# A change to a kernel

A Trainium2 kernel in raw Bass. Each change is traced through the code before it is run; then its result is given, and at the end why.

## The inputs

From the reference program:

~~~python
kernel_name = 'mk_flamingo_gated_d2_seqx_r4_4ac92a'
~~~

The reference program's inputs, by name, type and shape:

~~~text
x: float32 [8, 256, 256]
ctx_1024: float32 [8, 120, 256]
mask_Bx1xS2_bk0: bool [8, 1, 120]
mask_SxS2_fk0: float32 [256, 120]
mask_BxS2_bf0: bool [8, 120]
g_xattn: float32 [2]
g_ffn: float32 [2]
L0_xattn_Wq: float32 [256, 256]
L0_xattn_bq: float32 [256]
L0_xattn_Wk: float32 [256, 256]
L0_xattn_bk: float32 [256]
L0_xattn_Wv: float32 [256, 256]
L0_xattn_bv: float32 [256]
L0_xattn_Wo: float32 [256, 256]
L0_xattn_bo: float32 [256]
L0_ffn_Wq: float32 [16, 64, 256]
L0_ffn_Wk: float32 [16, 64, 256]
L0_ffn_Wv: float32 [8, 64, 256]
L0_ffn_Ws: float32 [16, 8, 256]
L0_ffn_Wd: float32 [16, 8, 256]
L0_ffn_Wo: float32 [8, 256, 64]
L1_xattn_W_q: float32 [256, 256]
L1_xattn_b_q: float32 [256]
L1_xattn_W_k: float32 [256, 256]
L1_xattn_b_k: float32 [256]
L1_xattn_W_v: float32 [256, 256]
L1_xattn_b_v: float32 [256]
L1_xattn_W_o: float32 [256, 256]
L1_xattn_b_o: float32 [256]
L1_ffn_Wg: float32 [256, 12]
L1_ffn_Wup: float32 [12, 256, 1024]
L1_ffn_bup: float32 [12, 1024]
L1_ffn_Wdown: float32 [12, 1024, 256]
L1_ffn_bdown: float32 [12, 256]
~~~

## The kernel

This version passes the check below. Parts that the changes do not touch are left out, as marked.

~~~python
from contextlib import ExitStack
import numpy as np
import concourse.bass as bass
from concourse import mybir
from concourse.alu_op_type import AluOpType as ALU
ACT = mybir.ActivationFunctionType
AX_X = mybir.AxisListType.X
F32 = mybir.dt.float32
F16 = mybir.dt.float16
I32 = mybir.dt.int32
U8 = mybir.dt.uint8
P = 128
# ... lines 13 to 20 left out
SK = 120
H = 16
DK = D // H
DH = 64
E0 = 8
# ... lines 26 to 28 left out
TPB = SQ // P
C = D // P
class Chain:
    def __init__(self, eng, sem, per=0, turn=0):
        self.eng, self.sem, self.base, self.per, self.n = eng, sem, turn * per, per, 0
# ... lines 34 to 41 left out
def bcast(ap, n):
    return ap.unsqueeze(2).to_broadcast([ap.shape[0], ap.shape[1], n])
# ... lines 44 to 52 left out
def rsqrt_all(dve, chain, s):
    chain(dve.tensor_scalar(s.var[:], s.mv[:, :, 1], EPS, None, ALU.add))
    chain(dve.tensor_scalar(s.nt[:].bitcast(I32), s.var[:].bitcast(I32), 1, None, ALU.logical_shift_right))
    chain(dve.tensor_scalar(s.rstd[:].bitcast(I32), s.nt[:].bitcast(I32), -1.0, RSQRT_SEED, ALU.mult, ALU.add))
    for _ in range(NEWTON_STEPS):
        chain(dve.tensor_tensor(s.nt[:], s.rstd[:], s.rstd[:], ALU.mult))
        chain(dve.scalar_tensor_tensor(s.nt[:], s.nt[:], -0.5, s.var[:], ALU.mult, ALU.mult))
        chain(dve.scalar_tensor_tensor(s.rstd[:], s.nt[:], 1.5, s.rstd[:], ALU.add, ALU.mult))
# ... lines 61 to 71 left out
def setup_stage(nc, a, s):
    with ExitStack() as ctx:
        sb = lambda name, shape, dt=F32: ctx.enter_context(nc.sbuf_tensor(name, shape, dt))
        sem = lambda name: ctx.enter_context(nc.semaphore(name))
# ... lines 76 to 80 left out
        rawo = sb("rawo", [P, C, E0, DH])
# ... lines 82 to 221 left out
def has_next(b):
    return within(b, 0, B - 1)
# ... lines 224 to 230 left out
def xattn_stage(nc, a, s, layer):
    t = f"x{layer}_"
    w = (s.w0, s.w1)[layer]
    with ExitStack() as ctx:
        sb = lambda name, shape, dt=F32: ctx.enter_context(nc.sbuf_tensor(t + name, shape, dt))
        sem = lambda name: ctx.enter_context(nc.semaphore(t + name))
# ... lines 237 to 249 left out
        add = two("add", [P, TPB, SK])
# ... lines 251 to 307 left out
        def _(pool):
# ... lines 309 to 313 left out
            with pool.Fori(0, B) as b:
                for u in range(XA_UNITS):
                    n = XA_UNITS * b + u
                    pool.wait_ge(s_max, 2 + n + 1)
                    pool.tensor_tensor(sc[u % 2][:], sc[u % 2][:], bcast(mx[u % 2][:], SK),
                                       ALU.subtract).then_inc(shifted, 1)
        @block.scalar
        def _(act):
            act.sem_inc(p_ready, 2)
            def evacuate(b, par, j):
                act.wait_ge(front_ready, XA_FRONT * b + j + 1)
                if j == XN_T:
                    if within(b, 1):
                        act.wait_ge(pv_done, 2 + XA_UNITS * (b - 1))
                    ins = act.activation(xt[par][:, 0].rearrange("p c q -> p (c q)"), front, ACT.Copy, scale=SPLIT)
                elif j == CTX_T:
                    ins = act.activation(ct[par][:, 0].rearrange("p c k -> p (c k)"), front[:, 0:C * SK], ACT.Copy, scale=SPLIT)
                else:
                    dst, n, col = (qf[par], SQ, 4 * layer) if j == Q_T else (kf[par], SK, 4 * layer + 2)
                    for m in range(C):
                        ins = act.activation(dst[:, m, :], front[:, m * n:(m + 1) * n], ACT.Identity,
                                             bias=s.bqk[:, col + m:col + m + 1], scale=1.0 / SPLIT)
                ins.then_inc(act_front, 1)
# ... lines 337 to 350 left out
            for j in XA_ACT:
                evacuate(0, 0, j)
            def slot(b, half, par):
                for u in range(XA_UNITS):
                    earlier(b, par, u, 1, pt_part)
                    if has_next(b) and u - 1 in XA_ACT:
                        evacuate(b + 1, 1 - par, u - 1)
# ... lines 358 to 365 left out
        def _(pe):
# ... lines 367 to 369 left out
            def project(b, half, par, j):
                pe.wait_ge(front_done, XA_FRONT * b + j + 1)
                if j == XN_T:
                    pe.wait_ge(xn_ready, b + 1)
                    for c in range(C):
                        for ti in range(TPB):
                            last = pe.transpose(front[:, c * SQ + ti * P:c * SQ + (ti + 1) * P],
                                                xn[par][:, ti, c * P:(c + 1) * P], s.ident[:])
                elif j == CTX_T:
                    pe.wait_ge(loaded[par], 32 * (half + 1))
                    for c in range(C):
                        last = pe.transpose(front[:, c * SK:(c + 1) * SK], c_in[par][:, c * P:(c + 1) * P],
                                            s.ident[0:SK, 0:SK])
                elif j == V_:
                    last = matmul3(pe, front[0:SK, 0:D], [(pair(ct[par], c, 0, SK), pair(w[2], c, 0, D)) for c in range(C)])
                else:
                    wj, src, n = (w[0], xt[par], SQ) if j == Q_T else (w[1], ct[par], SK)
                    for m in range(C):
                        last = matmul3(pe, front[:, m * n:(m + 1) * n],
                                       [(pair(wj, c, m * P, P), pair(src, c, 0, n)) for c in range(C)])
                last.then_inc(front_ready, 1)
# ... lines 391 to 426 left out
            for j in range(XA_FRONT):
                project(0, 0, 0, j)
# ... lines 429 to 431 left out
            def slot(b, half, par):
                for u in range(XA_UNITS):
                    if within(b, 0) and u + 2 < XA_UNITS:
                        score(b, par, u + 2)
                    elif has_next(b) and u + 2 >= XA_UNITS:
# ... lines 437 to 440 left out
                    if has_next(b) and u < XA_FRONT:
                        project(b + 1, half + par, 1 - par, u)
# ... lines 443 to 454 left out
        def _(dve):
# ... lines 456 to 469 left out
            def masks(half, par, chain):
                dve.wait_ge(loaded[par], 32 * (half + 1))
                chain(dve.tensor_copy(mf[par][:], m_in[par][:]))
                if layer == 0:
                    for ti in range(TPB):
                        chain(dve.tensor_scalar(add[par][:, ti, :], mf[par][:], MASKED, None, ALU.mult))
                else:
                    chain(dve.tensor_scalar(keep[par][:], mf[par][:], -1.0, 1.0, ALU.mult, ALU.add))
                    for ti in range(TPB):
                        chain(dve.scalar_tensor_tensor(add[par][:, ti, :], mf[par][:], NEG, s.causal[:, ti, :],
                                                       ALU.mult, ALU.add))
            def find_live(par, chain):
                if layer == 0:
                    chain(dve.tensor_reduce(live[par][:], mf[par][:], AX_X, ALU.min))
                    chain(dve.tensor_scalar(live[par][:], live[par][:], -1.0, 1.0, ALU.mult, ALU.add))
            def evacuate(b, par, j, chain):
                if j in XA_ACT:
                    dve.wait_ge(act_front, len(XA_ACT) * b + XA_ACT.index(j) + 1)
                if j == XN_T:
                    dve.scalar_tensor_tensor(xt[par][:, 1].rearrange("p c q -> p (c q)"), front, SPLIT,
                                             xt[par][:, 0].rearrange("p c q -> p (c q)"),
                                             ALU.mult, ALU.subtract).then_inc(front_done, 1)
                elif j == CTX_T:
                    dve.scalar_tensor_tensor(ct[par][:, 1].rearrange("p c k -> p (c k)"), front[:, 0:C * SK], SPLIT,
                                             ct[par][:, 0].rearrange("p c k -> p (c k)"),
                                             ALU.mult, ALU.subtract).then_inc(front_done, 1)
                    dve.sem_inc(load_free, 1)
                elif j == Q_T:
                    chain(dve.tensor_copy(qt[par][:, 0], qf[par][:]))
                    dve.tensor_tensor(qt[par][:, 1], qf[par][:], qt[par][:, 0], ALU.subtract).then_inc(front_done, 1)
                elif j == K_T:
                    if layer == 1:
                        chain(dve.tensor_tensor(kf[par][:], kf[par][:], bcast_mid(keep[par][:], C), ALU.mult))
                    chain(dve.tensor_copy(ks[par][:, 0], kf[par][:]))
                    dve.tensor_tensor(ks[par][:, 1], kf[par][:], ks[par][:, 0], ALU.subtract).then_inc(front_done, 1)
                    dve.wait_ge(front_done, XA_FRONT_CREDIT + XA_FRONT * b + K_T + 1)
                    for h in range(8):
                        ins = dve.tensor_scalar(km[par][:].rearrange("p l m h k -> p (l m) h k")[:, :, h, :],
                                                ks[par][:].rearrange("p l m k -> p (l m) k"),
                                                s.head_of[:, h:h + 1], None, ALU.mult)
                    ins.then_inc(km_ready, 1)
                else:
                    dve.wait_ge(front_ready, XA_FRONT * b + V_ + 1)
                    chain(dve.scalar_tensor_tensor(vf[par][:], front[0:SK, 0:D], 1.0 / SPLIT, s.bv[0:SK, layer, :],
                                                   ALU.mult, ALU.add))
                    v = vf[par][:].rearrange("k (h d) -> k h d", h=H)
                    chain(dve.tensor_copy(va[par][:, 0, :, 0:DK], v))
                    dve.tensor_tensor(va[par][:, 1, :, 0:DK], v, va[par][:, 0, :, 0:DK], ALU.subtract).then_inc(front_done, 1)
            def soft(b, par, u, chain):
# ... lines 519 to 521 left out
                chain(dve.scalar_tensor_tensor(sc[u % 2][:], S(u), UNSPLIT / DK ** 0.5,
                                               bcast_mid(add[par][:, u // 4, :], HG), ALU.mult, ALU.add))
                dve.tensor_reduce(mx[u % 2][:], sc[u % 2][:], AX_X, ALU.max).then_inc(s_max, 1)
# ... lines 525 to 529 left out
            def normalise(b, par, ti, chain):
# ... lines 531 to 534 left out
                dve.tensor_tensor(cn[:, ti, :].rearrange("p (h d) -> p h d", h=H), O(ti)[:, :, 0:DK],
                                  bcast(rs[:, ti, :], DK), ALU.mult).then_inc(o_done, 1)
# ... lines 537 to 540 left out
            def update(b, ti, chain):
                j = BACK * b + 2 * ti + 1
                dve.wait_ge(back_ready, j + 1)
                dve.scalar_tensor_tensor(s.xs[:].unsqueeze(1), back[:, 0:D].unsqueeze(1), s.tgu[:, layer:layer + 1],
                                         s.x[:, bass.ds(TPB * b + ti, 1), :], ALU.mult, ALU.add).then_inc(back_done, 1)
                dve.wait_ge(back_done, BACK + j + 1)
                chain(dve.tensor_tensor(s.xs[:], s.xs[:], s.bo[:, layer, :], ALU.add))
# ... lines 548 to 552 left out
            for j in range(XA_FRONT):
                evacuate(0, 0, j, chain)
            def slot(b, half, par):
# ... lines 556 to 558 left out
                for u in range(XA_UNITS):
                    if within(b, 0):
                        soft(b, par, u, core_chain)
                    if u == 0 and has_next(b):
# ... lines 563 to 581 left out
                    if has_next(b) and 1 <= u <= XA_FRONT:
                        evacuate(b + 1, 1 - par, u - 1, front_chain)
                if has_next(b):
# ... lines 585 to 592 left out
F_XN, F_GATES, F_V, F_Q, F_K = 0, 1, 2, 4, 8
FF_FRONT = 12
FF_FRONT_CREDIT = 1
PARTS = TPB * E0
RING_PARTS = 4
# ... lines 598 to 601 left out
def v_number(slot, n):
    if isinstance(slot, int) and slot <= 0:
        return PARTS * (slot + 1) + n
    return 2 * PARTS * slot + E0 + n
def z_number(slot, n):
    if isinstance(slot, int) and slot >= B - 1:
        return 2 * PARTS * (B - 1) + PARTS * (slot - B + 1) + n
    return 2 * PARTS * slot + n + (PARTS if n >= E0 else 0)
def ffn_stage(nc, a, s):
    t = "f_"
    with ExitStack() as ctx:
        sb = lambda name, shape, dt=F32: ctx.enter_context(nc.sbuf_tensor(t + name, shape, dt))
        sem = lambda name: ctx.enter_context(nc.semaphore(t + name))
        two = lambda name, shape, dt=F32: [sb(f"{name}{i}", shape, dt) for i in range(2)]
        xn = two("xn", [P, TPB, D])
        xt = two("xt", [P, 2, C, SQ], F16)
        qt = two("qt", [P, 2, H // 2, SQ], F16)
        kz = [sb(f"kz{i}", [P, 2, H, SQ], F16) for i in range(2)]
        g = sb("g", [P, TPB * GATES, E0])
        work, hit = sb("work", [P, TPB * GATES, E0]), sb("hit", [P, TPB * GATES, E0])
        sel = two("sel", [P, TPB, 2, H, E0])
        top = sb("top", [P, 3, TPB * GATES])
        mix = sb("mix", [P, TPB, H, E0])
        pv = sb("pv", [P, TPB, E0, DH])
        parts = [sb(f"part{i}", [P, H, DH]) for i in range(RING_PARTS)]
        vf = sb("vf", [P, H, DH])
        vh = two("vh", [P, 2, TPB, H, DH + 1], F16)
        mx, nb = two("mx", [P, TPB]), two("nb", [P, TPB])
        pr = two("pr", [P, TPB, SQ])
        pt = two("pt", [P, 2, TPB, TPB, P], F16)
        rs = two("rs", [P, 2 * TPB])
        at = two("at", [P, TPB, H, DH])
        selz = sb("selz", [P, TPB, H, E0])
        z = sb("z", [P, TPB, E0, DH])
        zt = sb("zt", [P, TPB, 2, E0 // 2, P], F16)
        ps = ctx.enter_context(nc.psum_tensor(t + "ps", [P, 8, 512], F32))
        front, back = ps[:, 0, :], ps[:, 1, :]
        S = lambda h: ps[:, 2 + h % 2, :].rearrange("p (t k) -> p t k", t=TPB)
        PT = lambda h: ps[:, 4 + h % 2, :]
        O = lambda h: ps[:, 6 + (h // 2) % 2, 0:4 * (DH + 1)].rearrange("p (h t d) -> p h t d", h=2, t=TPB)
        xn_ready = sem("xn_ready")
        front_ready = sem("front_ready")
        act_front = sem("act_front")
        front_done = sem("front_done")
# ... lines 646 to 652 stand in the diff
        v_done = sem("v_done")
        at_ready = sem("at_ready")
        z_ready = sem("z_ready")
        s_ready = sem("s_ready")
        s_max = sem("s_max")
        p_ready = sem("p_ready")
        pt_ready = sem("pt_ready")
        pt_hi = sem("pt_hi")
        pt_done = sem("pt_done")
        pv_done = sem("pv_done")
        o_done = sem("o_done")
        back_ready = sem("back_ready")
        act_back = sem("act_back")
        back_done = sem("back_done")
        zeroed = sem("zeroed")
        front_step, core_step, norm_step, back_step = (
            sem("front_step"), sem("core_step"), sem("norm_step"), sem("back_step"))
        block = ctx.enter_context(nc.Block())
        def earlier(b, par, h, lag, do):
            if h >= lag and within(b, 0):
                do(b, par, h - lag)
            elif h < lag and within(b, 1, B + 1):
                do(b - 1, 1 - par, h - lag + H)
        @block.gpsimd
        def _(pool):
            chain = Chain(pool, zeroed)
            for par in range(2):
                chain(pool.memset(vh[par][:, 0, :, :, DH:DH + 1], 1.0))
                chain(pool.memset(vh[par][:, 1, :, :, DH:DH + 1], 0.0))
                chain(pool.memset(kz[par][:].rearrange("p l h k -> p (l h k)").bitcast(F32), 0.0))
            def v_part(slot, n):
                number = v_number(slot, n)
                pool.wait_ge(part_used, number + 1)
                ti, e = n // E0, n % E0
                pool.tensor_tensor(parts[n % RING_PARTS][:], bcast_mid(pv[:, ti, e, :], H), bcast(mix[:, ti, :, e], DH),
                                   ALU.mult).then_inc(part_ready, 1)
            def z_part(slot, par, n):
                number = z_number(slot, n)
# ... lines 691 to 699 stand in the diff
            projected(0)
            for n in range(PARTS):
                v_part(-1, n)
            def slot(b, half, par):
                if within(b, 1, B + 1):
                    pool.wait_ge(selz_ready, b)
                    pool.wait_ge(at_ready, b)
                    for n in range(E0):
                        z_part(b, 1 - par, n)
                if has_next(b):
                    projected(b + 1)
                    for n in range(PARTS):
                        v_part(b, n)
                if within(b, 1, B + 1):
                    for n in range(E0, PARTS):
                        z_part(b, 1 - par, n)
            run_slots(pool, slot, 1)
        @block.scalar
        def _(act):
            act.sem_inc(p_ready, 2)
            def pt_part(b, par, h):
                act.wait_ge(pt_ready, 2 + H * b + h + 1)
                act.wait_ge(pv_done, H * b + h + 1)
                act.activation(pt[h % 2][:, 0].rearrange("p c t q -> p (c t q)"), PT(h), ACT.Copy,
                               scale=SPLIT).then_inc(pt_hi, 1)
            def evacuate(b, par, j):
                act.wait_ge(front_ready, FF_FRONT * b + j + 1)
                if j == F_XN:
                    if within(b, 1):
                        act.wait_ge(pv_done, 2 + H * (b - 1))
                    ins = act.activation(xt[par][:, 0].rearrange("p c q -> p (c q)"), front, ACT.Copy, scale=SPLIT)
                elif j == F_GATES:
                    act.activation(g[:].rearrange("p a e -> p (a e)"), front, ACT.Copy, scale=UNSPLIT)
                    ins = act.activation(mix[:], front.rearrange("p (t v h e) -> p t v h e", t=TPB, v=2, h=H)[:, :, 0],
                                         ACT.Exp, scale=-UNSPLIT)
                elif j < F_Q:
                    ins = act.activation(pv[:, j - F_V].rearrange("p e d -> p (e d)"), front, ACT.Copy, scale=UNSPLIT)
                elif j < F_K:
                    r = j - F_Q
                    ins = act.activation(qt[par][:, 0, 2 * r:2 * r + 2, :].rearrange("p m q -> p (m q)"), front,
                                         ACT.Copy, scale=1.0 / SPLIT)
                else:
                    r = j - F_K
                    for odd in range(2):
                        rows = slice(DH * odd, DH * odd + DH)
                        ins = act.activation(kz[par][rows, 0, 4 * r + odd:4 * r + 4:2, :],
                                             front[rows, :].rearrange("p (m k) -> p m k", m=2), ACT.Copy, scale=1.0 / SPLIT)
                ins.then_inc(act_front, 1)
            def v_part(b, par, ti):
                act.wait_ge(v_sum, TPB * b + ti + 1)
                act.activation(vh[par][:, 0, ti, :, 0:DH], vf[:], ACT.Copy).then_inc(v_hi, 1)
            def exps(b, h):
# ... lines 752 to 754 left out
                for ti in range(TPB):
                    ins = act.activation(pr[h % 2][:, ti, :], S(h)[:, ti, :], ACT.Exp, bias=nb[h % 2][:, ti:ti + 1],
                                         scale=UNSPLIT / DH ** 0.5)
# ... lines 758 to 763 left out
            for j in range(FF_FRONT):
                evacuate(0, 0, j)
            for ti in range(TPB):
                v_part(0, 0, ti)
            def slot(b, half, par):
                for h in range(H):
                    earlier(b, par, h, 1, pt_part)
                    if has_next(b):
                        if 0 <= h - 1 < FF_FRONT:
                            evacuate(b + 1, 1 - par, h - 1)
                        for ti in range(TPB):
                            if h == V_SUMMED[ti] + 1:
                                v_part(b + 1, 1 - par, ti)
# ... lines 777 to 784 left out
        def _(pe):
# ... lines 786 to 788 left out
            def score(b, par, h):
                if h == 0:
                    pe.wait_ge(front_done, FF_FRONT_CREDIT + FF_FRONT * (b + 1))
# ... lines 792 to 815 left out
                last.then_inc(pv_done, 1)
            def project(b, par, j):
                pe.wait_ge(front_done, FF_FRONT * b + j + 1)
                if j == F_XN:
                    pe.wait_ge(xn_ready, b + 1)
                    for c in range(C):
                        for ti in range(TPB):
                            last = pe.transpose(front[:, c * SQ + ti * P:c * SQ + (ti + 1) * P],
                                                xn[par][:, ti, c * P:(c + 1) * P], s.ident[:])
                elif j == F_GATES:
                    for ti in range(TPB):
                        last = matmul3(pe, front[:, ti * 256:(ti + 1) * 256],
                                       [(pair(xt[par], c, ti * P, P), pair(s.fg, c, 0, 2 * H * E0)) for c in range(C)])
                elif j < F_Q:
                    ti = j - F_V
                    last = matmul3(pe, front, [(pair(xt[par], c, ti * P, P), pair(s.fv, c, 0, E0 * DH)) for c in range(C)])
                else:
                    w, r = (s.fq, j - F_Q) if j < F_K else (s.fk, j - F_K)
                    for m in range(2):
                        last = matmul3(pe, front[:, m * SQ:(m + 1) * SQ],
                                       [(pair(w, c, (2 * r + m) * P, P), pair(xt[par], c, 0, SQ)) for c in range(C)])
                last.then_inc(front_ready, 1)
            def back_transposes(b, ti):
                pe.wait_ge(back_done, BACK + BACK * b + 2 * ti)
                pe.wait_ge(z_ready, TPB * b + ti + 1)
                for ec in range(E0 // 2):
                    last = pe.transpose(back[:, ec * P:(ec + 1) * P],
                                        z[:, ti, 2 * ec:2 * ec + 2, :].rearrange("p e d -> p (e d)"), s.ident[:])
                last.then_inc(back_ready, 1)
            def back_product(b, ti):
                pe.wait_ge(back_done, BACK + BACK * b + 2 * ti + 1)
                matmul3(pe, back[:, 0:D],
                        [(tuple(zt[:, ti, hl, ec, :] for hl in range(2)), tuple(s.fo[:, hl, ec, :] for hl in range(2)))
                         for ec in range(E0 // 2)]).then_inc(back_ready, 1)
            for j in range(FF_FRONT):
                project(0, 0, j)
            score(0, 0, 0)
            score(0, 0, 1)
            def slot(b, half, par):
                for h in range(H):
                    earlier(b, par, h, LAG, times_v)
                    if within(b, 0):
                        transposes(b, h)
                    if within(b, 0) and h + 2 < H:
                        score(b, par, h + 2)
                    elif has_next(b) and h + 2 >= H:
                        score(b + 1, 1 - par, h + 2 - H)
                    if has_next(b) and h < FF_FRONT:
                        project(b + 1, 1 - par, h)
                    if within(b, 2, B + 2):
                        if h == 0:
                            back_transposes(b - 2, 1)
                        if h == 1:
                            back_product(b - 2, 1)
                    if within(b, 1, B + 1):
                        if h == 7:
                            back_transposes(b - 1, 0)
                        if h == 8:
                            back_product(b - 1, 0)
            run_slots(pe, slot, 2)
        @block.vector
        def _(dve):
            dve.sem_inc(front_done, FF_FRONT_CREDIT)
            dve.sem_inc(part_used, RING_PARTS)
            dve.sem_inc(pt_done, 2)
            dve.sem_inc(o_done, 2)
            dve.sem_inc(back_done, BACK)
            def gate_choice(par, part, chain):
                chosen = sel[par][:].rearrange("p t v h e -> p (t v h) e")
                src = g if part < 2 else work
                if part % 2 == 0:
                    chain(dve.tensor_reduce(top[:, 0, :], src[:], AX_X, ALU.max))
                    chain(dve.tensor_tensor(hit[:], src[:], bcast(top[:, 0, :], E0), ALU.is_equal))
                    chain(dve.tensor_tensor(hit[:], hit[:], bcast_mid(s.rank[:, E1 - E0:E1], TPB * GATES), ALU.mult))
                elif part == 1:
                    chain(dve.tensor_reduce(top[:, 1, :], hit[:], AX_X, ALU.max))
                    chain(dve.tensor_tensor(chosen, hit[:], bcast(top[:, 1, :], E0), ALU.is_equal))
                    chain(dve.scalar_tensor_tensor(work[:], chosen, MASKED, g[:], ALU.mult, ALU.add))
                else:
                    chain(dve.tensor_reduce(top[:, 1, :], hit[:], AX_X, ALU.max))
                    chain(dve.tensor_tensor(hit[:], hit[:], bcast(top[:, 1, :], E0), ALU.is_equal))
                    chain(dve.tensor_tensor(chosen, chosen, hit[:], ALU.add))
            def sigmoids(chain):
                chain(dve.tensor_scalar(mix[:], mix[:], 1.0, None, ALU.add))
                chain(dve.reciprocal(mix[:], mix[:]))
            def gate_weights(par):
                dve.scalar_tensor_tensor(mix[:], mix[:], SPLIT, sel[par][:, :, 0], ALU.mult, ALU.mult).then_inc(gates_ready, 1)
            def evacuate(b, par, j):
                dve.wait_ge(act_front, FF_FRONT * b + j + 1)
                if F_XN < j < F_Q:
                    dve.sem_inc(front_done, 1)
                    return
                if j == F_XN:
                    ins = dve.scalar_tensor_tensor(xt[par][:, 1].rearrange("p c q -> p (c q)"), front, SPLIT,
                                                   xt[par][:, 0].rearrange("p c q -> p (c q)"), ALU.mult, ALU.subtract)
                elif j < F_K:
                    m = slice(2 * (j - F_Q), 2 * (j - F_Q) + 2)
                    ins = dve.scalar_tensor_tensor(qt[par][:, 1, m, :].rearrange("p m q -> p (m q)"), front, 1.0 / SPLIT,
                                                   qt[par][:, 0, m, :].rearrange("p m q -> p (m q)"), ALU.mult, ALU.subtract)
                else:
                    for odd in range(2):
                        rows = slice(DH * odd, DH * odd + DH)
                        hs = slice(4 * (j - F_K) + odd, 4 * (j - F_K) + 4, 2)
                        ins = dve.scalar_tensor_tensor(kz[par][rows, 1, hs, :],
                                                       front[rows, :].rearrange("p (m k) -> p m k", m=2),
                                                       1.0 / SPLIT, kz[par][rows, 0, hs, :], ALU.mult, ALU.subtract)
                ins.then_inc(front_done, 1)
            def normalised_x(b, par):
                for ti in range(TPB):
                    tile = bass.ds(TPB * b + ti, 1)
                    ins = dve.tensor_scalar(xn[par][:, ti, :], s.x[:, tile, :], s.mv[:, tile, 0], s.rstd[:, tile],
                                            ALU.subtract, ALU.mult)
                ins.then_inc(xn_ready, 1)
            def v_part(slot, n):
                ti, e, number = n // E0, n % E0, v_number(slot, n)
                if e == 0:
                    return
                if n == E0 + 1:
                    dve.wait_ge(v_hi, TPB * (slot + 1) + 1)
                    dve.wait_ge(v_done, TPB * (slot + 1) + 1)
                dve.wait_ge(part_ready, number + 1)
                part = parts[n % RING_PARTS]
                if e == 1:
                    dve.tensor_tensor(vf[:], parts[0][:], part[:], ALU.add).then_inc(part_used, 2)
                else:
                    dve.tensor_tensor(vf[:], vf[:], part[:], ALU.add).then_inc(part_used, 1)
                dve.wait_ge(part_used, RING_PARTS + number + 1)
                if e == E0 - 1:
                    dve.sem_inc(v_sum, 1)
            def v_lo(b, par, ti):
                dve.wait_ge(v_hi, TPB * b + ti + 1)
                dve.tensor_tensor(vh[par][:, 1, ti, :, 0:DH], vf[:], vh[par][:, 0, ti, :, 0:DH],
                                  ALU.subtract).then_inc(v_done, 1)
# ... lines 949 to 955 stand in the diff
                    dve.sem_inc(z_ready, 1)
            def maxima(b, h, chain):
                dve.wait_ge(s_ready, H * b + h + 1)
                dve.wait_ge(p_ready, H * b + h + 1)
                chain(dve.tensor_reduce(mx[h % 2][:], S(h), AX_X, ALU.max))
                dve.tensor_scalar(nb[h % 2][:], mx[h % 2][:], -UNSPLIT / DH ** 0.5, None, ALU.mult).then_inc(s_max, 1)
            def pt_part(b, par, h):
                dve.wait_ge(pt_hi, H * b + h + 1)
                dve.scalar_tensor_tensor(pt[h % 2][:, 1].rearrange("p c t q -> p (c t q)"), PT(h), SPLIT,
                                         pt[h % 2][:, 0].rearrange("p c t q -> p (c t q)"),
                                         ALU.mult, ALU.subtract).then_inc(pt_done, 1)
            def normalise(b, par, hp):
                chain = Chain(dve, norm_step, 1, H // 2 * b + hp)
                h = 2 * hp
                dve.wait_ge(pv_done, 2 + H * b + h + 2)
                r = rs[hp % 2][:].rearrange("p (h t) -> p h t", h=2)
                chain(dve.reciprocal(r, O(h)[:, :, :, DH]))
                for ti in range(TPB):
                    ins = dve.tensor_tensor(at[par][:, ti, h:h + 2, :], O(h)[:, :, ti, 0:DH], bcast(r[:, :, ti], DH), ALU.mult)
                ins.then_inc(o_done, 1)
            def back_lo(b, ti):
                dve.wait_ge(act_back, TPB * b + ti + 1)
                dve.tensor_tensor(zt[:, ti, 1].rearrange("p c q -> p (c q)"), back,
                                  zt[:, ti, 0].rearrange("p c q -> p (c q)"), ALU.subtract).then_inc(back_done, 1)
            def update(b, ti):
                chain = Chain(dve, back_step, UPDATE_LINKS, TPB * b + ti)
                j = BACK * b + 2 * ti + 1
                dve.wait_ge(back_ready, j + 1)
                dve.scalar_tensor_tensor(s.xs[:].unsqueeze(1), back[:, 0:D].unsqueeze(1), s.tgu[:, 2:3],
                                         s.x[:, bass.ds(TPB * b + ti, 1), :], ALU.mult, ALU.add).then_inc(back_done, 1)
                dve.wait_ge(back_done, BACK + j + 1)
                chain(keep_tile(dve, chain, s, TPB * b + ti))
                chain.close()
            chain = Chain(dve, front_step)
            normalised_x(0, 0)
            for j in range(FF_FRONT):
                evacuate(0, 0, j)
            sigmoids(chain)
            for part in range(4):
                gate_choice(0, part, chain)
            gate_weights(0)
            for ti in range(TPB):
                for n in range(E0 * ti, E0 * ti + E0):
                    v_part(-1, n)
                v_lo(0, 0, ti)
            def slot(b, half, par):
                front_chain = Chain(dve, front_step, FF_FRONT_LINKS, b + 1)
                core_chain = Chain(dve, core_step, H, b)
                for h in range(H):
                    if within(b, 0):
                        maxima(b, h, core_chain)
                    if h == 0 and has_next(b):
# ... lines 1008 to 1013 stand in the diff
                            normalise(b, par, (h - 4) // 2)
                        elif h < 4 and within(b, 1, B + 1):
                            normalise(b - 1, 1 - par, (h - 4) // 2 + H // 2)
                            if h == 2:
                                dve.wait_ge(o_done, 2 + H // 2 * b)
                                dve.sem_inc(at_ready, 1)
                    if within(b, 2, B + 2):
                        if h == 1:
                            back_lo(b - 2, 1)
                        if h == 2:
                            update(b - 2, 1)
                    if within(b, 1, B + 1):
                        for n in Z_STEPS.get(h, ()):
                            z_part(b, n)
                        if h == 8:
                            back_lo(b - 1, 0)
                        if h == 9:
                            update(b - 1, 0)
                    if has_next(b):
                        for ti in range(TPB):
                            if h == V_SUMMED[ti] + 1:
# ... lines 1035 to 1042 stand in the diff
                            gate_choice(1 - par, h - GATES_STEP, front_chain)
                        if h == GATES_STEP + 3:
                            gate_weights(1 - par)
                            front_chain.close()
            run_slots(dve, slot, 2)
            rsqrt_all(dve, Chain(dve, s.stage_step[2]), s)
GATES_STEP = F_GATES + 1
V_SUMMED = [max(h for h in V_STEPS if E0 * ti + E0 - 1 in V_STEPS[h]) for ti in range(TPB)]
FF_FRONT_LINKS = 14
UPDATE_LINKS = 4
M = HID // P
BT = TPB * P
NB = (TOP1 * TILES * P + E1 * (BT - 1)) // BT
CHOICES = TOP1 * TILES
UP_PAIRS = M // 2
GATHER_GROUP = 4
LAST_TURN = (NB - 4) // 2
ROUTE_SEMS = ("xn_ready", "tr_ready", "tr_hi", "tr_done", "gate_done", "cw_exp", "cwt_ready",
              "cwt_done", "b_ready", "b_done", "dve_step", "cw_ready", "shifted", "masks_made",
              "sel_ready", "counted", "slots_ready", "sent")
EXPERT_SEMS = ("up_hi", "up_split", "down_hi", "down_split", "turned", "xt_hi", "xt_split", "u_ready",
               "h_gelu", "h_hi", "h_done", "y_ready", "y_done")
LOAD_SEMS = tuple(f"{n}{i}" for n in ("u_loaded", "d_loaded", "x_loaded", "y_stored") for i in range(2))
COMBINE_SEMS = ("added", "stored", *(f"fetched{n}" for n in range(CHOICES // GATHER_GROUP)))
def run_blocks(eng, slot):
    for j in range(3):
        slot(j, j % 2, j // 2)
    with eng.Fori(1, LAST_TURN) as i:
        slot(2 * i + 1, 1, i)
        slot(2 * i + 2, 0, i + 1)
    for j in range(2 * LAST_TURN + 1, NB):
        slot(j, j % 2, j // 2)
def moe_stage(nc, a, s, out):
    t = "m_"
    rows_in, rows_out = s.rows_in, nc.dram_tensor("expert_out", (NB * BT, D), F32).ap()
    with ExitStack() as ctx:
        sb = lambda name, shape, dt=F32: ctx.enter_context(nc.sbuf_tensor(t + name, shape, dt))
        sems = {name: ctx.enter_context(nc.semaphore(t + name))
                for name in (*ROUTE_SEMS, *EXPERT_SEMS, *LOAD_SEMS, *COMBINE_SEMS)}
        sem = lambda name: sems[name]
# ... lines 1083 to 1096 left out
def route(nc, s, t, sem, ps, xt, rows_in, slot_of, weight_of, expert_of):
# ... lines 1098 to 1108 left out
    with ExitStack() as prep:
# ... lines 1110 to 1116 left out
        before, ones = sb("before", [P, P], F16), sb("ones", [P, P], F16)
# ... lines 1118 to 1203 left out
        def _(dve):
# ... lines 1205 to 1217 left out
            for r in range(TOP1):
                most = top[:, min(r, 1), :]
                chain(dve.tensor_reduce(most, src, AX_X, ALU.max))
                chain(dve.tensor_tensor(hit[:], src, bcast(most, E1), ALU.is_equal))
                chain(dve.tensor_tensor(hit[:], hit[:], bcast_mid(s.rank[:], TILES), ALU.mult))
                chain(dve.tensor_reduce(top[:, 2, :], hit[:], AX_X, ALU.max))
                chain(dve.tensor_tensor(chosen[:, r], hit[:], bcast(top[:, 2, :], E1), ALU.is_equal))
                if r < TOP1 - 1:
                    chain(dve.scalar_tensor_tensor(work[:], chosen[:, r], MASKED, src, ALU.mult, ALU.add))
                    src = work[:]
            chain(dve.tensor_tensor(sel[:], chosen[:, 0], chosen[:, 1], ALU.add))
            chain(dve.tensor_tensor(sel[:], sel[:], chosen[:, 2], ALU.add))
            dve.tensor_copy(sel16[:], sel[:]).then_inc(sel_ready, 1)
            dve.tensor_tensor(work[:], g[:], bcast(top[:, 0, :], E1), ALU.subtract).then_inc(shifted, 1)
# ... lines 1232 to 1234 left out
            chain(dve.tensor_scalar(filled[:], TOTAL, float(BT - 1), None, ALU.add))
# ... lines 1236 to 1238 left out
            for e in range(1, E1):
                chain(dve.tensor_tensor(ends[:, e:e + 1], ends[:, e - 1:e], blocks[:, e:e + 1], ALU.add))
            chain(dve.tensor_tensor(start[:], ends[:], blocks[:], ALU.subtract))
            chain(dve.scalar_tensor_tensor(place[:], bcast_mid(start[:], TILES), float(BT), RANK, ALU.mult, ALU.add))
            for r in range(TOP1):
                chain(dve.tensor_tensor(picked[:, r], chosen[:, r], place[:], ALU.mult))
            chain(dve.tensor_reduce(slot_f[:], picked[:].rearrange("p r t e -> p (r t) e"), AX_X, ALU.add))
            dve.tensor_copy(slot_of[:], slot_f[:]).then_inc(slots_ready, 1)
            chain(dve.tensor_tensor(past[:], bcast(nth_f[:], E1), bcast_mid(ends[0:1, :], NB), ALU.is_ge))
            chain(dve.tensor_reduce(expert_f[:], past[:], AX_X, ALU.add))
# ... lines 1249 to 1251 left out
            chain(dve.tensor_reduce(top[:, 1, :], cw[:], AX_X, ALU.add))
            chain(dve.reciprocal(top[:, 2, :], top[:, 1, :]))
            chain(dve.tensor_scalar(top[:, 2, :], top[:, 2, :], s.tg[:, 3:4], None, ALU.mult))
            dve.tensor_tensor(cw[:], cw[:], bcast(top[:, 2, :], E1), ALU.mult).then_inc(cw_ready, 1)
# ... lines 1256 to 1258 left out
            chain(dve.tensor_reduce(slot_f[:], picked[:].rearrange("p r t e -> p (r t) e"), AX_X, ALU.add))
            dve.tensor_scalar(weight_of[:], slot_f[:], UNSPLIT, None, ALU.mult)
            for tile in range(TILES):
                dve.wait_ge(b_ready, tile + 1)
                dve.tensor_tensor(s.x[:, tile, :], s.x[:, tile, :], ps[:, 2 + tile % 2, 0:D], ALU.add).then_inc(b_done, 1)
# ... lines 1264 to 1318 left out
        for par in range(2):
# ... lines 1320 to 1426 left out
        def output(j, par, turn, wait=True):
# ... lines 1428 to 1447 left out
def combine(nc, s, t, sem, sb, rows_out, slot_of, weight_of, out):
# ... lines 1449 to 1451 left out
    with nc.Block() as block:
# ... lines 1453 to 1458 left out
        def _(dve):
            for n in range(CHOICES):
# ... lines 1461 to 1465 left out
                dve.scalar_tensor_tensor(s.x[:, tile, :], back[:, n, :], weight_of[:, n:n + 1], s.x[:, tile, :],
                                         ALU.mult, ALU.add).then_inc(added, 1)
# ... lines 1468 to 1475 left out
def build(nc, a, out):
    s = Store()
    with ExitStack() as ctx:
# ... lines 1479 to 1482 left out
        s.fq, s.fk = sb("fq", [P, 2, C, H * DH], F16), sb("fk", [P, 2, C, H * DH], F16)
        s.fv = sb("fv", [P, 2, C, E0 * DH], F16)
        s.fg = sb("fg", [P, 2, C, 2 * H * E0], F16)
        s.fo = sb("fo", [P, 2, E0 // 2, D], F16)
# ... lines 1487 to 1541 left out
~~~

## The check

Each version is built for the chip and then run in the instruction-level simulator with its race detector on. The run must end, and the outputs must be finite and agree with the reference within bounds. A version can fail by a data race, a semaphore race, a deadlock, NaN or inf, wrong values, a read of memory that it has not written, or a refusal by the build. The simulator fills memory that was never written with NaN and refuses most reads of bytes that still belong to an earlier tile.

## Change 1, to the kernel above

~~~diff
--- before.py
+++ after.py
@@ -646,7 +646,6 @@
         gates_ready = sem("gates_ready")
         selz_ready = sem("selz_ready")
         part_ready = sem("part_ready")
-        zpart_made = sem("zpart_made")
         part_used = sem("part_used")
         v_sum = sem("v_sum")
         v_hi = sem("v_hi")
@@ -691,9 +690,7 @@
                 pool.wait_ge(part_used, number + 1)
                 ti, e = n // E0, n % E0
                 part = parts[n % RING_PARTS]
-                pool.tensor_tensor(part[:], at[par][:, ti], bcast(selz[:, ti, :, e], DH), ALU.mult).then_inc(zpart_made, 1)
-                pool.wait_ge(zpart_made, PARTS * (slot - 1) + n + 1)
-                pool.tensor_tensor(part[:, 0:H // 2], part[:, 0:H // 2], part[:, H // 2:H], ALU.add).then_inc(part_ready, 1)
+                pool.tensor_tensor(part[:], at[par][:, ti], bcast(selz[:, ti, :, e], DH), ALU.mult).then_inc(part_ready, 1)
             def projected(b):
                 pool.wait_ge(gates_ready, b + 1)
                 pool.wait_ge(front_done, FF_FRONT_CREDIT + FF_FRONT * b + F_V + TPB)
@@ -949,7 +946,7 @@
             def z_part(slot, n):
                 ti, e, number = n // E0, n % E0, z_number(slot, n)
                 dve.wait_ge(part_ready, number + 1)
-                dve.tensor_reduce(z[:, ti, e, :], parts[n % RING_PARTS][:, 0:H // 2, :].rearrange("p h d -> p d h"), AX_X,
+                dve.tensor_reduce(z[:, ti, e, :], parts[n % RING_PARTS][:].rearrange("p h d -> p d h"), AX_X,
                                   ALU.add).then_inc(part_used, 1)
                 if e == E0 - 1:
                     dve.wait_ge(part_used, RING_PARTS + number + 1)
@@ -1008,6 +1005,8 @@
                         normalised_x(b + 1, 1 - par)
                     if h == 0 and within(b, 1, B + 1):
                         dve.tensor_copy(selz[:], sel[1 - par][:, :, 1]).then_inc(selz_ready, 1)
+                    if has_next(b) and 0 <= h - 1 < FF_FRONT:
+                        evacuate(b + 1, 1 - par, h - 1)
                     earlier(b, par, h, LAG, pt_part)
                     if h % 2 == 0:
                         if h >= 4 and within(b, 0):
@@ -1035,8 +1034,6 @@
                                 v_lo(b + 1, 1 - par, ti)
                         for n in V_STEPS.get(h, ()):
                             v_part(b, n)
-                        if 0 <= h - 1 < FF_FRONT:
-                            evacuate(b + 1, 1 - par, h - 1)
                         if h == GATES_STEP:
                             sigmoids(front_chain)
                         if GATES_STEP <= h < GATES_STEP + 4:
~~~

### Trace

1. Hunks in order.
 - Semaphore `zpart_made` is dropped.
 - Pool `z_part` keeps one product into `part`, which now increments `part_ready`; the halving add and its wait go.
 - Vector `z_part` reduces all H = 16 heads of `parts[n % 4]` into `z[:, ti, e, :]`.
 - In the Vector `slot`, `evacuate(b + 1, 1 - par, h - 1)` moves ahead of `earlier(b, par, h, LAG, pt_part)`, `normalise`, `back_lo`, `update`, `z_part`, `v_lo` and `v_part`. It touches `act_front`, `front_done`, bank 0, `xt`, `qt` and `kz`.

2. Does the z sum keep its value and bounds? A part is `[P, H, DH]`. The product fills all 16 heads, and the view "p h d -> p d h" gives [128, 64, 16], reduced to [128, 64]. Formerly heads 0..7 were added to 8..15 and eight were reduced. The sum is the same up to fp32 rounding, and both operands are fp32 in SBUF.

3. Are the z counts still sound? Each z part still makes one `part_ready` and one `part_used` increment. Pool's `pool.wait_ge(part_used, number + 1)` guards the ring slot, and Vector's `dve.wait_ge(part_ready, number + 1)` now follows the product directly. The dropped wait ordered only the product before the halving add, both gone. No printed line still names `zpart_made`, so this half closes.

4. Does moving `evacuate` disturb bank 0 or `front_done`? Its own `dve.wait_ge(act_front, FF_FRONT * b + j + 1)` still precedes the read of `front`. ACT reached that count only after `front_ready`. The order of j is unchanged, so the increments of `front_done` come in the same sequence. Data order holds; what remains is whether the wait can be met at the new place.

5. What does ACT need before j = F_XN? In ACT slot b at h = 1 it runs `pt_part(b, par, 0)`, then `evacuate(b + 1, 1 - par, 0)`. With argument b+1 the latter does `act.wait_ge(pv_done, 2 + H * b)`. The `2 +` matches a credit of two: `normalise` for heads h and h+1 waits for `2 + H * b + h + 2`. So at slot b = 1 the wait is for 18, meaning 16 real products: head 15 of batch 0 must be finished. At slot 0 the wait is for 2, met by the credit.

6. When does head 15 finish? PE runs `earlier(b, par, h, LAG, times_v)`, so head 15 of b-1 falls at h = LAG - 1 of slot b. Vector runs `pt_part` for it at the same h. `times_v` consumes both halves of `pt`, and the low half comes from that Vector `pt_part`, which increments `pt_done`. The wait inside `times_v` is in lines left out, but the product cannot be correct without that order.

7. What is LAG? Its definition is left out. The old order bounds it: Vector waited on `act_front` for F_XN at the end of h = 1, so head 15's `pt_part` had to be issued by h = 1, giving LAG ≤ 2. `normalise` takes heads 0 and 1 at h = 4 and heads 14 and 15 at h = 2, which leaves one slot after a lag of 2. ACT uses a literal lag of 1 for its own half, while Vector and PE use the separate name. LAG = 2 fits best; 1 is not excluded by print.

8. Slot b = 1, h = 1 with LAG = 2. Vector now issues `evacuate(2, 1 - par, 0)` first, waiting for `act_front` ≥ 25. ACT waits for `pv_done` ≥ 18. PE's `times_v` for head 15 of batch 0 needs Vector's `pt_part(0, ..., 15)`. That call is the next statement on the same Vector stream, behind the blocked wait. The cycle is Vector → ACT → PE → Vector. In the old order `pt_part` came first and broke it.

9. Can later trips also stick? At h = 5, ACT's `pt_part` for head 4 needs `pv_done` for heads up to 2; Vector did `pt_part` of head 2 at h = 4. So the moved evacuations of j ≥ 1 are satisfiable, and only F_XN from slot 1 on meets the cycle. With LAG = 1, head 15 would be handled at h = 0 and F_XN would be fine too.

10. Do other waits passed over matter? At h = 2, `normalise` and `update` now follow evacuation j = 1, whose ACT side waits on `front_ready` and on `pt_part` of head 1 (heads up to 15 of the previous batch). No need for `o_done` or `back_done` is visible there.

11. Weighing: the z change closes at `dve.wait_ge(part_ready, number + 1)`. The move of `evacuate` ahead of `pt_part` produces a three-engine wait cycle in the second feed-forward slot on every schedule, if LAG is 2. The forecast is a deadlock, with the unseen LAG as the residual doubt.

Verdict before the run: it deadlocks (chance of passing: 16 in 100).

### Result

The version deadlocked.

~~~text
DeadlockException: Deadlock detected!
simulate(): machine quiescent with 32 timeline(s) still parked — deadlock:
  core 0 I-11970: parked on SemWait { wait: SyncWait { sync_type: semaphore, id: 97, ant_name: Some("barrier_Pool_Activation_PE_DVE_SP_release"), wait_mode: sem_ge_imm, wait_value: Some(1), wait_reg: None }, receive_overhead_ns: 0 }
  core 0 I-3971: parked on SemWait { wait: SyncWait { sync_type: semaphore, id: 158, ant_name: Some("f_at_ready"), wait_mode: sem_ge_imm, wait_value: Some(1), wait_reg: None }, receive_overhead_ns: 8 }
  core 0 I-4656: parked on SemWait { wait: SyncWait { sync_type: semaphore, id: 166, ant_name: Some("f_pv_done"), wait_mode: sem_ge_imm, wait_value: Some(18), wait_reg: None }, receive_overhead_ns: 8 }
  core 0 I-6288: parked on SemWait { wait: SyncWait { sync_type: semaphore, id: 165, ant_name: Some("f_pt_done"), wait_mode: sem_ge_imm, wait_value: Some(18), wait_reg: None }, receive_overhead_ns: 29 }
[cut]
~~~

## Trying a fix

Step 8 found this fault. `f_pv_done` at 18 is ACT's F_XN wait in slot 1; `f_pt_done` at 18 is likely PE's, for head 15 of batch 0. Vector's line is not in the cut message. The lagged `pt_part` must precede `evacuate`.

~~~diff
--- before.py
+++ after.py
@@ -1006,7 +1006,7 @@
                     if h == 0 and within(b, 1, B + 1):
                         dve.tensor_copy(selz[:], sel[1 - par][:, :, 1]).then_inc(selz_ready, 1)
+                    earlier(b, par, h, LAG, pt_part)
                     if has_next(b) and 0 <= h - 1 < FF_FRONT:
                         evacuate(b + 1, 1 - par, h - 1)
-                    earlier(b, par, h, LAG, pt_part)
                     if h % 2 == 0:
                         if h >= 4 and within(b, 0):
~~~

Vector now issues `pt_part` for head 15 before it waits for F_XN, so PE can finish that product and ACT can proceed. The evacuation still precedes `normalise`, `z_part` and `v_part`. No count or allocation changes. PE projects before the back work of the same step, so that work adds no cycle. The single-product z part keeps one increment each way. The left-out waits and step tables carry the remaining doubt, which is small. Chance of passing: 92 in 100.

The patched version passed the check.

The run confirms that issuing `pt_part` before the evacuation ends the deadlock; the patched version was not run on a chip. The patch cures the fault, and the z hunks stay. It gives up the evacuation's place ahead of `pt_part` in every step, although step 9 puts the cycle at F_XN alone. Moving only that evacuation behind `earlier` is another possible mend, not run.

## Why change 1 failed

The deciding rule comes from the code: each stream issues in order, so a wait must not stand ahead of the increment that its own producer needs through the other engines. Before the change the evacuation stood later in the step, behind `earlier` and `v_part`.

The Trainium skill's page "Debugging Trainium Hangs" lists unsatisfiable semaphore waits as a cause of hangs, so a chip would hang too (not run).

The trace in hindsight. The forecast of a deadlock was right. Steps 5, 6 and 8 decided it, and their order of events holds.

Steps 6 and 7 rested on left-out lines: the wait inside `times_v` and the value of LAG. The result settles the second: with a lag of 1 the cycle would not form, while the old order allows at most 2, so LAG is 2. That the parked PE wait is the one inside `times_v` stays likely.

The z path without the halving add, closed in steps 2 and 3, is left untouched by the patched version, which passes.

To carry over. When a wait is moved earlier on one engine's stream, follow what its producer waits for through the other engines and check that nothing needed there is issued by the same stream after the moved wait; test the trip where a wait on that path first exceeds its starting credit, as ACT's wait on `pv_done` does here.
